# A change to a kernel

A Trainium2 kernel in raw Bass. Each change is traced through the code before it is run; then its result is given, and at the end why.

## The inputs

From the reference program:

~~~python
kernel_name = 'mk_adaln_d1_jaxref_r8_f9d887'
~~~

The reference program's inputs, by name, type and shape:

~~~text
L0_attn_x: float32 [4, 1024, 256]
L0_attn_Wq: float32 [256, 256]
L0_attn_Wk: float32 [256, 64]
L0_attn_Wv: float32 [256, 64]
L0_attn_Wout: float32 [256, 256]
L0_ffn_gate_w: float32 [64, 256]
L0_ffn_gate_bias: float32 [64]
L0_ffn_w1: float32 [64, 64, 256]
L0_ffn_w2: float32 [64, 256, 64]
L0_ffn_shared_up: float32 [256, 256]
L0_ffn_shared_down: float32 [256, 256]
L0_c: float32 [4, 256]
L0_wmod: float32 [256, 1536]
~~~

## The kernel

This version passes the check below. Parts that the changes do not touch are left out, as marked.

~~~python
from contextlib import ExitStack
import numpy as np
import concourse.bass as bass
from concourse import mybir
F32 = mybir.dt.float32
BF16 = mybir.dt.bfloat16
F32R = mybir.dt.float32r
ALU = mybir.AluOpType
ACT = mybir.ActivationFunctionType
AX = mybir.AxisListType
P = 128
B, T, C = 4, 1024, 256
NT = T // P
CK = C // P
# ... lines 15 to 17 left out
QKV = (NH + 2 * NKV) * HD
HALF = HD // 2
PARTS = 6
KS = PARTS * HD
E, NG, TOPG, TOPK = 64, 8, 4, 6
EG = E // NG
EI = 64
SH = 256
RSF = 2.5
TH = 512
NTH = T // TH
TPH = TH // P
NSH = SH // P
NCH = E * EI // P
NQ = NSH + NCH
RING = 4
UNROLL = RING
FREE = 2
MODS = (0, 1, 3, 4)
TURNS = NCH // UNROLL
assert TURNS == NT
STEPS = NTH * NKV * NT
MASKED, SENTINEL, CHOSEN = -3.0e38, -3.2e38, 3.0e38
LN_EPS, RMS_EPS, SUM_EPS = 1e-5, 1e-6, 1e-20
def hold(eng, held, sem, value):
    eng.wait_ge(sem, value)
    eng.sem_inc(held, 1)
class Chain:
    def __init__(self, eng, sem, held, base=0, row=None, per=0):
        self.eng, self.sem, self.held, self.base, self.row, self.per = eng, sem, held, base, row, per
        self.n = 0
    def add(self, ins):
        ins.then_inc(self.sem, 1)
        self.n += 1
    def settle(self, apart=False):
        k = self.base + self.n
        if self.row is not None:
            k = self.row * self.per + k
        if apart:
            hold(self.eng, self.held, self.sem, k)
        else:
            self.eng.wait_ge(self.sem, k)
    def step(self, ins, apart=False):
        self.add(ins)
        self.settle(apart)
NP = NT // 2
# ... lines 64 to 70 stand in the diff
EARLY = 2 * C
QKV_BANKS = (3, 4)
PASSES = ((0, 0), (0, 1), (1, 0))
def tile_of(per, n, k=0):
    return n * per + (per + k)
def half_of(q, g):
    return q * NTH + (g + 1 + NTH)
# ... lines 78 to 84 stand in the diff
            return ctx.enter_context(nc.sbuf_tensor(name, shape, dt))
        def sb_under(name, shape, dt=F32):
            with nc.sbuf_tensor(name, shape, dt) as t:
                return t
        def sem(name):
            return ctx.enter_context(nc.semaphore(name))
        psum = ctx.enter_context(nc.psum_tensor("psum", [P, 8, 512], F32))
# ... lines 92 to 98 stand in the diff
        gate_parts = sb("gate_parts", [P, 2, CK, E], F32R)
        minus_half = sb("minus_half", [P, NT])
        c_sb = sb("c_sb", [P, CK, B])
        silu = sb("silu", [P, CK, B])
        modcol = sb("modcol", [P, len(MODS) * CK, B])
# ... lines 104 to 120 left out
        KT = sb("KT", [KS, NKV, T], BF16)
# ... lines 122 to 127 left out
        hid_parts = sb("hid_parts", [P, 2, 2, T], F32R)
# ... lines 129 to 134 left out
        relu_w = sb("relu_w", [P, NTH, TH])
# ... lines 136 to 140 left out
        wdense = sb("wdense", [P, NT, E])
        tmp_all = sb("tmp_all", [P, 4, 576])
        tmp = [tmp_all[:, i, :] for i in range(4)]
        w1_ring = sb("w1_ring", [P, RING, CK, P])
        w2_ring = sb("w2_ring", [P, RING, C])
        flat = probs[:, :, :, :].rearrange("p a g t -> p (a g t)")
        enc_flat = encT[:, :, :].rearrange("p k t -> p (k t)")
        wmod_sb = flat[:, 0:CK * 6 * C].rearrange("p (k n) -> p k n", k=CK)
        siluB = flat[:, CK * 6 * C:CK * 6 * C + CK * B * P].rearrange("p (k b n) -> p k b n", k=CK, b=B)
        rowtmp = enc_flat[:, 0:2 * B * C]
        wqkv_full = enc_flat[:, 2 * B * C:2 * B * C + CK * QKV].rearrange("p (k n) -> p k n", k=CK)
        gate_full = enc_flat[:, 2 * B * C + CK * QKV:2 * B * C + CK * (QKV + E)].rearrange("p (k n) -> p k n", k=CK)
        gw_ring = flat[:, 0:RING * T].rearrange("p (s t) -> p s t", s=RING)
        h_full1 = flat[:, 0:CK * 2 * P].rearrange("p (k n) -> p k n", k=CK)
# ... lines 155 to 162 stand in the diff
        x_loaded = sem("x_loaded")
        x_rest_loaded = sem("x_rest_loaded")
        tables_loaded = sem("tables_loaded")
        w_loaded = sem("w_loaded")
# ... lines 167 to 178 left out
        held_pool = sem("held_pool")
        held_sp = sem("held_sp")
        held_pe = sem("held_pe")
# ... lines 182 to 215 left out
        xn_ready = sem("xn_ready")
        xnT_ready = sem("xnT_ready")
        h_modulated = sem("h_modulated")
        hT_ready = sem("hT_ready")
# ... lines 220 to 225 stand in the diff
        wT_stored = sem("wT_stored")
        chunk_loaded = [sem(f"chunk_loaded{s}") for s in range(RING)]
        gw_loaded = [sem(f"gw_loaded{s}") for s in range(RING)]
        w1_hi = sem("w1_hi")
        w1_lo = sem("w1_lo")
        w2_hi = sem("w2_hi")
        w2_lo = sem("w2_lo")
        h_psum = sem("h_psum")
        h_relued = sem("h_relued")
        hid_ready = sem("hid_ready")
        hid_hi = sem("hid_hi")
        hid_lo = sem("hid_lo")
        weighted = sem("weighted")
# ... lines 239 to 247 left out
        def loads_before(b, i, slot):
            return b * TURNS + i if slot < 2 else b * (TURNS + 1) + i + 1
        @block.sync
        def _(sp):
            wm = wmod.rearrange("(k p) n -> p k n", p=P)
            sp.dma_start(c_sb[:, :, :], cT.rearrange("(k p) b -> p k b", p=P)).then_inc(wmod_loaded, 16)
            sp.dma_start(xs[:, 0:NT, :], x[0:T, :].rearrange("(t p) c -> p t c", p=P)).then_inc(x_loaded, 16)
            sp.dma_start(wmod_sb[:, :, 0:EARLY], wm[:, :, 0:EARLY]).then_inc(wmod_loaded, 16)
            sp.dma_start(ident[:, :], eye).then_inc(qkv_w_loaded, 16)
            sp.dma_start(wqkv_full[:, :, 0:C], wq.rearrange("(k p) n -> p k n", p=P)).then_inc(qkv_w_loaded, 16)
            sp.dma_start(wqkv_full[:, :, C:C + 64], wk.rearrange("(k p) n -> p k n", p=P)).then_inc(qkv_w_loaded, 16)
            sp.dma_start(wqkv_full[:, :, C + 64:QKV], wv.rearrange("(k p) n -> p k n", p=P)).then_inc(qkv_w_loaded, 16)
            sp.dma_start(cos_sb[:, :, :], cos.rearrange("(t p) f -> p t f", p=P)).then_inc(tables_loaded, 16)
# ... lines 261 to 267 stand in the diff
            for g in range(G):
                sp.dma_start(wout_sb[32 * g:32 * g + HD, :, :], wo[g]).then_inc(w_loaded, 16)
            sp.dma_start(xs[:, NT:B * NT, :], x[T:B * T, :].rearrange("(t p) c -> p t c", p=P)).then_inc(x_rest_loaded, 16)
            def row(b, more):
                hold(sp, held_sp, w2_lo, b * NQ + FREE)
                for q in range(NSH):
                    sp.dma_start(w1_ring[:, q + 2, :, :],
# ... lines 275 to 281 stand in the diff
                    for j in range(UNROLL):
                        hold(sp, held_sp, w2_lo, b * NQ + i * UNROLL + (NSH + j - RING + 1 + FREE))
                        hold(sp, held_sp, weighted, b * (2 * NCH) + i * (2 * UNROLL) + (2 * j + 2))
                        for k in range(2):
                            src = wT[bass.ds(i * 2 * UNROLL + (2 * j + k), 1), :].broadcast_to([EI, T])
                            sp.dma_start(gw_ring[EI * k:EI * k + EI, j, :], src).then_inc(gw_loaded[j], 16)
                        sp.dma_start(w1_ring[:, j, :, :],
                                     w1[:, bass.ds(i * UNROLL * P + j * P, P)].rearrange("(k p) n -> p k n", p=P)
                                     ).then_inc(chunk_loaded[j], 16)
                        sp.dma_start(w2_ring[:, j, :], w2[bass.ds(i * UNROLL * P + j * P, P), :]
                                     ).then_inc(chunk_loaded[j], 16)
                for h in range(2):
                    hold(sp, held_sp, row_done, b * 2 + (h + 1))
                    n = NT // 2
                    sp.dma_start(out[bass.ds(b * T + h * (T // 2), T // 2), :].rearrange("(t p) c -> p t c", p=P),
                                 xs[:, bass.ds(b * NT + h * n, n), :]).then_inc(stored, 16)
            rows(sp, row)
            hold(sp, held_sp, stored, B * 32)
        @block.tensor
        def _(pe):
            def psum_b(k):
                return psum[:, k, :].bitcast(BF16)
            def mod_columns(mods):
                for m in mods:
                    for k in range(CK):
                        o = psum[:, 0, (m * CK + k) * B:(m * CK + k + 1) * B]
                        for c in range(CK):
                            lo = MODS[m] * C + k * P
                            mm = pe.matmul(o, wmod_sb[:, c, lo:lo + P], silu[:, c, :],
                                           start=(c == 0), stop=(c == CK - 1))
                mm.then_inc(mod_cols, 1)
            def mod_gate(r, mod):
                for b in range(B):
                    o = psum[:, b // 2, (b % 2) * C:(b % 2 + 1) * C]
                    for c in range(CK):
                        mm = pe.matmul(o, siluB[:, c, b, :], wmod_sb[:, c, mod * C:(mod + 1) * C],
                                       start=(c == 0), stop=(c == CK - 1))
                mm.then_inc(mod_rows, 1)
# ... lines 320 to 322 left out
            pe.sem_inc(chunk_used, FREE)
            pe.sem_inc(h_psum, NTH)
# ... lines 325 to 327 left out
            def transpose_x(n):
                pe.wait_ge(p_xn, tile_of(1, n, 1))
                pe.wait_ge(p_mod, tile_of(1, n))
                for k in range(CK):
                    mm = pe.transpose(psum[:, 2, k * P:(k + 1) * P], xn1[:, k * P:(k + 1) * P], ident[:, :])
                mm.then_inc(p_xnT, 1)
# ... lines 334 to 336 left out
            def project_into(n, bank):
                pe.wait_ge(p_h, tile_of(1, n, 1))
                for k in range(CK):
                    for a, c in PASSES:
                        mm = pe.matmul(psum[:, bank, 0:QKV], h1_parts[:, a, k, :], wqkv_parts[:, c, k, :],
                                       start=(k == 0 and (a, c) == PASSES[0]),
                                       stop=(k == CK - 1 and (a, c) == PASSES[-1]))
                mm.then_inc(p_qkv, 1)
            def transpose_stack(bank, heads):
                for i, h in enumerate(heads):
                    mm = pe.transpose(psum_b(bank)[0:KS, i * P:(i + 1) * P],
                                      stack[:, h, :, :].rearrange("p a d -> p (a d)"), ident_b[:, :])
                mm.then_inc(p_stackT, 1)
# ... lines 350 to 369 left out
            for i in range(NT):
# ... lines 371 to 381 left out
                if i + 2 < NT:
                    transpose_x(i + 2)
                pe.wait_ge(p_copied, tile_of(3, i))
                transpose_low(i, 5)
# ... lines 386 to 392 stand in the diff
                    n = 2 * st + pair
                    if n == 2:
                        pe.wait_ge(bank_read, b * (NT // 2) + 2)
                    if n >= 3:
                        pe.wait_ge(exp_done, b * 2 * STEPS + (n - 2))
                    for k in range(2):
                        mm = pe.matmul(psum[:, 2 * (n % 3) + k, :], KT[:, kv, s * P:(s + 1) * P],
                                       QT[:, kv * G + 2 * pair + k, th * TH:(th + 1) * TH], start=True, stop=True)
                    mm.then_inc(logits_ready, 1)
                def attend(st):
# ... lines 403 to 406 left out
                    if s == 0 and st >= NT:
                        pe.wait_ge(o_copied, b * NTH * NKV + st // NT)
                    for g in range(G):
                        mm = pe.matmul(psum[32 * g:32 * g + 32, 6, :], V1[:, s, kv, :], probs[:, st % 3, g, :],
                                       start=(s == 0), stop=(s == NT - 1))
                    mm.then_inc(pv_done, 1)
                def project_out(i, kvs):
                    bank, col = (7, (i % 2) * C) if i < TPH else (i - TPH, 0)
                    for kv in kvs:
                        mm = pe.matmul(psum[:, bank, col:col + C], encT[:, kv, i * P:(i + 1) * P],
                                       wout_sb[:, kv, :], start=(kv == 0), stop=(kv == NKV - 1))
                    if kv == NKV - 1:
                        mm.then_inc(y_psum, 1)
                def transpose_pair(p, bank):
                    for ii in range(2):
                        pe.wait_ge(xn_ready, b * NT + (2 * p + ii + 1))
                        for k in range(CK):
                            mm = pe.transpose(psum[:, bank, (2 * k + ii) * P:(2 * k + ii + 1) * P],
                                              xn[:, 2 * p + ii, k * P:(k + 1) * P], ident[:, :])
                    mm.then_inc(xnT_ready, 1)
                def router(h):
                    pe.wait_ge(hT_ready, b * NP + (h + 1) * (NP // 2))
                    for k in range(CK):
                        for a, c in PASSES:
                            mm = pe.matmul(psum[0:E, 6 + h, :], gate_parts[:, a, k, :],
# ... lines 432 to 434 left out
                    mm.then_inc(logit_psum, 1)
                def transpose_scores(h):
                    hold(pe, held_pe, escore, b * 2 + (h + 1))
                    for ii in range(TPH):
                        mm = pe.transpose(psum[:, 6 + h, ii * E:(ii + 1) * E], exp_T[:, h, ii * P:(ii + 1) * P],
                                          ident[0:E, 0:E])
                    mm.then_inc(scores_psum, 1)
                pe.wait_ge(p_copied, tile_of(3, b * NT + (NT - 1), 3))
                pe.wait_ge(p_v, tile_of(1, b * NT + (NT - 1), 1))
                for st in range(STEPS + 1):
# ... lines 445 to 457 left out
                    if st == NORM_STEPS[0]:
                        pe.wait_ge(y_read, b * NT + TPH)
# ... lines 460 to 463 left out
                pe.wait_ge(enc_ready, b * ENC_ROW + (NTH * NKV - 1))
                for i in range(TPH, NT):
                    project_out(i, range(NKV - 1))
                for i in range(TPH, NT):
                    pe.wait_ge(enc_ready, b * ENC_ROW + (NTH * NKV - 1 + i - TPH + 1))
                    project_out(i, [NKV - 1])
                    if i == TPH + 1:
                        pe.wait_ge(o_copied, b * NTH * NKV + NTH * NKV)
# ... lines 472 to 476 left out
                def up_chunk(hslot, q):
                    for g in range(NTH):
                        pe.wait_ge(h_relued, half_before(q, g))
                        if g == 0:
                            pe.wait_ge(w1_lo, q + 1)
                        for k in range(CK):
                            for a, c in PASSES:
                                mm = pe.matmul(psum[:, g, :], w1_parts[:, a, hslot, k, :],
# ... lines 485 to 487 left out
                        mm.then_inc(h_psum, 1)
                def down_chunk(hslot, q, first=False):
                    for i in range(NT):
                        if i == 0:
                            pe.wait_ge(w2_lo, q + (1 + FREE))
                        if i % TPH == 0:
                            pe.wait_ge(hid_lo, half_of(q, i // TPH))
                        for a, c in PASSES:
                            mm = pe.matmul(psum[:, 4 + i // 2, (i % 2) * C:(i % 2 + 1) * C],
                                           hid_parts[:, a, hslot, i * P:(i + 1) * P], w2_parts[:, c, hslot, :],
                                           start=(first and i % 2 == 0 and (a, c) == PASSES[0]), stop=True,
                                           skip_group_check=True)
                    mm.then_inc(chunk_used, 1)
                transpose_scores(1)
                up_chunk(0, b * NQ)
                nxt = b * NT + NT
# ... lines 504 to 518 stand in the diff
                    up_chunk(0, q)
                    if second:
# ... lines 521 to 534 stand in the diff
                with pe.Fori(0, TURNS - 1) as i:
                    turn(i, more, more)
                turn(TURNS - 1, more, False)
                down_chunk(1, b * NQ + (NQ - 1))
            rows(pe, row)
        @block.scalar
        def _(act):
# ... lines 542 to 548 left out
            act.sem_inc(h_relued, NTH)
            act.sem_inc(hid_hi, NTH)
# ... lines 551 to 558 left out
            def square(n, i, bank=3):
                act.wait_ge(p_qkv, tile_of(1, n, 1))
                act.activation(V1[:, bass.ds(i, 1), :, 0:HD].squeeze(1),
                               psum[:, bank, NQK * HD:QKV].rearrange("p (k d) -> p k d", k=NKV),
                               ACT.Copy).then_inc(p_v, 1)
# ... lines 564 to 574 left out
            def copy_stack(n, k, dst, bank):
                act.wait_ge(p_stackT, tile_of(3, n, k))
                h = dst.shape[1]
                act.activation(dst, psum[:, bank, :].bitcast(BF16)[0:KS, 0:h * P].rearrange("p (h t) -> p h t", h=h),
                               ACT.Copy).then_inc(p_copied, 1)
# ... lines 580 to 606 left out
            def row(b, more):
# ... lines 608 to 631 left out
                def split_w1(hslot, slot, q, loads, first=False):
                    act.wait_ge(chunk_loaded[slot], loads * 32 + 32)
                    if not first:
                        act.wait_ge(h_psum, q * 2)
                    act.activation(w1_parts[:, 0, hslot, :, :], w1_ring[:, slot, :, :], ACT.Copy).then_inc(w1_hi, 1)
                def split_w2(hslot, slot, q, loads):
                    act.wait_ge(chunk_loaded[slot], loads * 32 + 32)
                    act.wait_ge(chunk_used, q + (FREE - 1))
                    act.activation(w2_parts[:, 0, hslot, :], w2_ring[:, slot, :], ACT.Copy).then_inc(w2_hi, 1)
                def relu(q):
                    for g in range(NTH):
# ... lines 643 to 648 stand in the diff
                        if g == 0:
                            act.wait_ge(chunk_used, q + (FREE - 1))
                        act.activation(hid_parts[:, 0, hslot, g * TH:(g + 1) * TH], hid_full[:, g, :],
                                       ACT.Copy).then_inc(hid_hi, 1)
                shared = b * (TURNS + 1)
                expose(0)
                modulate_pair(2, 4)
                split_w1(0, 2, b * NQ, shared, True)
                modulate_pair(3, 5)
                split_w1(1, 3, b * NQ + 1, shared, True)
                expose(1)
                nxt = b * NT + NT
                split_w2(0, 2, b * NQ, shared)
# ... lines 662 to 672 stand in the diff
                        q = b * NQ + i * UNROLL + (NSH + j)
                        relu(q)
                        if j < UNROLL - 1:
                            split_w1((j + 1) % 2, j + 1, q + 1, loads_before(b, i, j + 1))
                        elif not (isinstance(i, int) and i == TURNS - 1):
                            split_w1(0, 0, q + 1, loads_before(b, i + 1, 0))
                        split_w2(j % 2, j, q, loads_before(b, i, j))
                        if second and j == 0:
                            square(n, i)
                        if second and j == 2:
# ... lines 683 to 689 stand in the diff
                        copy_high(n, i)
                with act.Fori(0, TURNS - 1) as i:
                    turn(i, more, more)
                turn(TURNS - 1, more, False)
            rows(act, row)
        @block.gpsimd
        def _(pool):
# ... lines 697 to 704 left out
            pool.sem_inc(w2_lo, FREE)
            def rstd_tile(n):
                ch = Chain(pool, pool_stat_chain, held_pool, 0, n, 1)
                hold(pool, held_pool, p_stats, tile_of(1, n, 1))
                ch.step(pool.tensor_scalar(rstd1[:, :], mv1[:, 1:2], LN_EPS, None, ALU.add))
                pool.tensor_tensor(rstd1[:, :], rstd1[:, :], minus_half[:, 0:1], ALU.pow).then_inc(p_rstd, 1)
            def lo_tile(n):
                hold(pool, held_pool, p_mod, tile_of(1, n, 1))
                pool.tensor_tensor(h1_parts[:, 1, :, :], h1_full[:, :, :], h1_parts[:, 0, :, :],
                                   ALU.subtract).then_inc(p_h, 1)
            def rms_tile(n, ahead=False):
# ... lines 716 to 722 left out
                pool.tensor_scalar(rrms[:, 0:1], rrms[:, 0:1], HD ** -0.5, None, ALU.mult).then_inc(p_rrms, 1)
# ... lines 724 to 745 left out
            def row(b, more):
                ch = Chain(pool, pool_chain, held_pool, 0, b, POOL_ROW)
                for g, (lo, hi) in enumerate(NORM_GROUPS):
                    hold(pool, held_pool, stats_ready, b * 3 + (g + 1))
                    r = rstd2[:, lo:hi]
                    ch.step(pool.tensor_scalar(r, mv2[:, lo:hi, 1], LN_EPS, None, ALU.add))
                    pool.tensor_tensor(r, r, minus_half[:, lo:hi], ALU.pow).then_inc(rstd_ready, 1)
                assert ch.n == POOL_ROW
                def split_w1(hslot, slot, q):
                    hold(pool, held_pool, w1_hi, q + 1)
                    pool.tensor_tensor(w1_parts[:, 1, hslot, :, :], w1_ring[:, slot, :, :], w1_parts[:, 0, hslot, :, :],
                                       ALU.subtract).then_inc(w1_lo, 1)
                def split_w2(hslot, slot, q):
# ... lines 759 to 764 stand in the diff
                split_w1(0, 2, b * NQ)
                split_w1(1, 3, b * NQ + 1)
# ... lines 767 to 773 stand in the diff
                    for j in range(UNROLL):
                        q = b * NQ + i * UNROLL + (NSH + j)
# ... lines 776 to 789 stand in the diff
            rows(pool, row)
        @block.vector
        def _(dve):
            su = Chain(dve, dve_chain, held)
# ... lines 794 to 796 left out
            dve.sem_inc(hid_ready, NTH)
            dve.sem_inc(hid_lo, NTH)
            dve.sem_inc(weighted, 2 * RING)
# ... lines 800 to 806 left out
            def take_columns(mods, which):
                dve.wait_ge(mod_cols, which)
                lo, hi = mods[0] * CK * B, (mods[-1] + 1) * CK * B
# ... lines 810 to 813 left out
            def stats_tile(n, b=None):
                ch = Chain(dve, stat_chain, held, 0, n, 2)
                hold(dve, held, p_xn, tile_of(1, n))
                ch.add(dve.bn_stats(stats1[:, :], xs[:, bass.ds(n, 1), :].squeeze(1)))
                if b is not None:
                    hold(dve, held, p_mod, tile_of(1, n))
                    dve.tensor_copy(curmod1[:, :], modcol[:, 0:2 * CK, bass.ds(b, 1)].squeeze(2)).then_inc(mods_set, 1)
                ch.settle(apart=True)
                ch.step(dve.bn_aggr(mv1[:, :], stats1[:, :]))
                if b is not None:
                    dve.wait_ge(mods_set, b + 1)
                dve.sem_inc(p_stats, 1)
            def normalise_tile(n):
                dve.wait_ge(p_rstd, tile_of(1, n, 1))
                dve.wait_ge(p_xnT, tile_of(1, n))
                dve.tensor_scalar(xn1[:, :], xs[:, bass.ds(n, 1), :].squeeze(1), mv1[:, 0:1], rstd1[:, 0:1],
                                  ALU.subtract, ALU.mult).then_inc(p_xn, 1)
# ... lines 831 to 873 left out
            for i in range(NT):
                if i + 2 < NT:
                    stats_tile(i + 2)
                    normalise_tile(i + 2)
                rotate_tile(i, i, QKV_BANKS[i % 2])
                split_tile(i)
            dve.wait_ge(mod_rows_copied, 2)
            g = modrow[:, :, :, :].rearrange("p r b c -> p (r b c)")
            su.step(dve.tensor_scalar(rowtmp, g, 0.0, 2.0, ALU.is_ge, ALU.mult))
# ... lines 883 to 889 stand in the diff
            dve_setup = su.n
            def row(b, more):
                ch = Chain(dve, dve_chain, held, dve_setup, b, DVE_ROW)
                def xrow(i):
                    return xs[:, bass.ds(b * NT + i, 1), :].squeeze(1)
                def divide(u):
                    th, kv = u // NKV, u % NKV
                    dve.wait_ge(pv_done, b * STEPS + (u + 1) * NT)
                    dve.tensor_copy(o_sb[:, u % 2, :], psum[:, 6, :]).then_inc(o_copied, 1)
                    hold(dve, held, o_copied, b * NTH * NKV + (u + 1))
                    ch.step(dve.stream_shuffle(o_den[:, :], o_sb[:, u % 2, :], [HD] * 32))
                    w = P if u == NTH * NKV - 1 else TH
                    for a in range(0, TH, w):
                        ch.step(dve.reciprocal(o_den[:, a:a + w], o_den[:, a:a + w]))
                        dve.tensor_tensor(encT[:, kv, th * TH + a:th * TH + a + w], o_sb[:, u % 2, a:a + w],
                                          o_den[:, a:a + w], ALU.mult).then_inc(enc_ready, 1)
                def add_out(i):
                    bank, col = (7, (i % 2) * C) if i < TPH else (i - TPH, 0)
                    dve.wait_ge(y_psum, b * NT + (i + 1))
                    dve.tensor_tensor(gated_y[:, i % 2, :], psum[:, bank, col:col + C],
                                      modrow[:, 0, bass.ds(b, 1), :].squeeze(1), ALU.mult).then_inc(y_read, 1)
# ... lines 911 to 923 left out
                def normalise(g):
                    dve.wait_ge(rstd_ready, b * 3 + (g + 1))
                    for i in range(*NORM_GROUPS[g]):
                        dve.tensor_scalar(xn[:, i, :], xrow(i), mv2[:, i, 0:1], rstd2[:, i:i + 1],
                                          ALU.subtract, ALU.mult).then_inc(xn_ready, 1)
                def split_pair(p):
                    hi, lo = (hT_parts[:, a, :, 2 * p * P:2 * (p + 1) * P] for a in range(2))
                    dve.wait_ge(h_modulated, b * NP + (p + 1))
                    ch.step(dve.tensor_copy(hi, h_full[p][:, :, :]))
                    dve.tensor_tensor(lo, h_full[p][:, :, :], hi, ALU.subtract).then_inc(hT_ready, 1)
# ... lines 934 to 940 stand in the diff
                                             bias_sb[:, :].unsqueeze(1).broadcast_to([P, TPH, E]), ALU.add))
                for u in range(NTH * NKV - 1):
                    if u == NKV:
                        for i in range(TPH):
                            add_out(i)
                        norm_stats(0, TPH)
# ... lines 947 to 949 left out
                    if u == NTH * NKV - 3:
# ... lines 951 to 970 left out
                hi = tmp[0][:, 0:NT * NG * 4].rearrange("p (g e) -> p g e", e=4)
                lo = tmp[1][:, 0:NT * NG * 4].rearrange("p (g e) -> p g e", e=4)
                ch.add(dve.tensor_tensor(hi, sg[:, :, 0:4], sg[:, :, 4:8], ALU.max))
                ch.step(dve.tensor_tensor(lo, sg[:, :, 0:4], sg[:, :, 4:8], ALU.min))
                for w, off in ((2, 0), (1, 256)):
                    mn = tmp[2][:, off:off + NT * NG * w].rearrange("p (g e) -> p g e", e=w)
                    mx = tmp[2][:, 128 + off:128 + off + NT * NG * w].rearrange("p (g e) -> p g e", e=w)
                    hi2 = tmp[3][:, off:off + NT * NG * w].rearrange("p (g e) -> p g e", e=w)
                    lo2 = tmp[3][:, 128 + off:128 + off + NT * NG * w].rearrange("p (g e) -> p g e", e=w)
                    ch.add(dve.tensor_tensor(hi2, hi[:, :, 0:w], hi[:, :, w:2 * w], ALU.max))
                    ch.add(dve.tensor_tensor(mn, hi[:, :, 0:w], hi[:, :, w:2 * w], ALU.min))
# ... lines 982 to 1002 stand in the diff
                ch.step(dve.memset(cand[:, :, E:VW], SENTINEL), apart=True)
                best = tmp[0][:, 512:512 + NT * 8].rearrange("p (t k) -> p t k", t=NT)
                for i in range(NT):
                    ch.add(dve.max(best[:, i, :], cand[:, i, 0:E]))
                ch.settle()
                ch.step(dve.memset(best[:, :, TOPK:8], SENTINEL), apart=True)
                for i in range(NT):
                    ch.add(dve.match_replace(cand[:, i, :], best[:, i, :], cand[:, i, :], CHOSEN))
                ch.settle()
                ch.step(dve.scalar_tensor_tensor(out=wdense[:, :, :], in0=cand[:, :, 0:E], scalar=0.5 * CHOSEN, in1=sc3,
                                                 op0=ALU.is_ge, op1=ALU.mult))
                total = tmp[1][:, 512:512 + NT]
# ... lines 1015 to 1061 stand in the diff
                    turn(i, more, more)
                turn(TURNS - 1, more, False)
                dve.wait_ge(chunk_used, b * NQ + (NQ + FREE))
                for h in range(2):
                    for i in range(h * NT // 2, (h + 1) * NT // 2):
                        ch.step(dve.tensor_tensor(gated_y[:, i % 2, :], psum[:, 4 + i // 2, (i % 2) * C:(i % 2 + 1) * C],
                                                  modrow[:, 1, bass.ds(b, 1), :].squeeze(1), ALU.mult))
                        ch.add(dve.tensor_tensor(xrow(i), xrow(i), gated_y[:, i % 2, :], ALU.add))
                        if i % 2:
                            dve.sem_inc(bank_read, 1)
                    ch.settle()
# ... lines 1073 to 1080 left out
def kernel(L0_attn_x, L0_attn_Wq, L0_attn_Wk, L0_attn_Wv, L0_attn_Wout, L0_ffn_gate_w, L0_ffn_gate_bias,
# ... lines 1082 to 1085 left out
    arrays = {
        "x": np.asarray(L0_attn_x).reshape(B * T, C),
        "cT": np.asarray(L0_c).T,
        "wmod": L0_wmod,
        "wq": L0_attn_Wq, "wk": L0_attn_Wk, "wv": L0_attn_Wv, "wout": L0_attn_Wout,
        "gate_w": np.asarray(L0_ffn_gate_w).T,
        "gate_bias": L0_ffn_gate_bias,
        "w1": np.asarray(L0_ffn_w1).reshape(E * EI, C).T,
        "w2": np.asarray(L0_ffn_w2).transpose(0, 2, 1).reshape(E * EI, C),
        "up": np.asarray(L0_ffn_shared_up).T,
# ... lines 1096 to 1102 stand in the diff
    args = [nc.dram_tensor(k, v.shape, mybir.dt.from_np(v.dtype), kind="ExternalInput").ap()
            for k, v in arrays.items()]
    args.append(nc.dram_tensor("out", (B * T, C), F32, kind="ExternalOutput").ap())
    adaln_layer(nc, *args)
    r = run_bass_kernel_spmd(nc, [arrays], core_ids=[0])
    return r.results[0]["out"].reshape(B, T, C)
~~~

## The check

Each version is built for the chip and then run in the instruction-level simulator with its race detector on. The run must end, and the outputs must be finite and agree with the reference within bounds. A version can fail by a data race, a semaphore race, a deadlock, NaN or inf, wrong values, a read of memory that it has not written, or a refusal by the build. The simulator fills memory that was never written with NaN and refuses most reads of bytes that still belong to an earlier tile.

## Change 1, to the kernel above

~~~diff
--- before.py
+++ after.py
@@ -64,7 +64,7 @@
 ENC_ROW = NTH * NKV - 1 + TPH
 NORM_GROUPS = ((0, TPH), (TPH, TPH + 2), (TPH + 2, NT))
 NORM_STEPS = (47, 51)
-DVE_ROW = 112
+DVE_ROW = 122
 POOL_ROW = 3
 DVE_TILE = 13
 POOL_RMS, POOL_KEYS = 3, 2
@@ -78,7 +78,7 @@
 def half_before(q, g):
     return q * NTH + (g + 1)
 def adaln_layer(nc, x, cT, wmod, wq, wk, wv, wout, gate_w, gate_bias, w1, w2, up, down, cos, sin,
-                eye, before, out):
+                eye, out):
     wT = nc.dram_tensor("gate_weights_T", [E, T], F32, kind="Internal").ap()
     with ExitStack() as ctx:
         def sb(name, shape, dt=F32):
@@ -92,7 +92,6 @@
         ident = sb("ident", [P, P])
         ident_b = sb("ident_b", [P, P], BF16)
         cos_sb, sin_sb = sb("cos_sb", [P, NT, HALF]), sb("sin_sb", [P, NT, HALF])
-        before_sb = sb("before_sb", [P, NG, NG])
         bias_sb = sb("bias_sb", [P, E])
         wqkv_parts = sb("wqkv_parts", [P, 2, CK, QKV], F32R)
         wout_sb = sb("wout_sb", [P, NKV, C])
@@ -155,8 +154,8 @@
         h_full = [h_full0, h_full0, h_full0, h_full1]
         relued = flat[:, RING * T:(RING + 1) * T].rearrange("p (g t) -> p g t", g=NTH)
         hid_full = flat[:, (RING + 1) * T:(RING + 2) * T].rearrange("p (g t) -> p g t", g=NTH)
-        scores = enc_flat[:, 0:NT * E]
-        sbias = enc_flat[:, NT * E:2 * NT * E]
+        scores = relu_w[:, 0, :]
+        sbias = relu_w[:, 1, :]
         squares = o_den
         exp_T = tmp_all[:, :, :].rearrange("p a t -> p (a t)")[0:E, 0:T].rearrange("p (h t) -> p h t", h=2)
         wT_sb = tmp_all[:, :, :].rearrange("p a t -> p (a t)")[0:E, 0:T]
@@ -220,6 +219,7 @@
         logit_psum = sem("logit_psum")
         escore = sem("escore")
         scores_psum = sem("scores_psum")
+        scores_read = sem("scores_read")
         w_ready = sem("w_ready")
         wT_psum = sem("wT_psum")
         wT_copied = sem("wT_copied")
@@ -261,7 +261,6 @@
             sp.dma_start(sin_sb[:, :, :], sin.rearrange("(t p) f -> p t f", p=P)).then_inc(tables_loaded, 16)
             sp.dma_start(wmod_sb[:, :, EARLY:6 * C], wm[:, :, EARLY:6 * C]).then_inc(wmod_rest_loaded, 16)
             sp.dma_start(gate_full, gate_w.rearrange("(k p) e -> p k e", p=P)).then_inc(w_loaded, 16)
-            sp.dma_start(before_sb[:, :, :], before.unsqueeze(0).broadcast_to([P, NG, NG])).then_inc(w_loaded, 16)
             sp.dma_start(bias_sb[:, :], gate_bias.unsqueeze(0).broadcast_to([P, E])).then_inc(w_loaded, 16)
             sp.wait_ge(zeros_set, 1)
             wo = wout.rearrange("(k g h) c -> g h k c", k=NKV, g=G)
@@ -275,7 +274,7 @@
                                  up[:, q * P:(q + 1) * P].rearrange("(k p) n -> p k n", p=P)
                                  ).then_inc(chunk_loaded[q + 2], 16)
                     sp.dma_start(w2_ring[:, q + 2, :], down[q * P:(q + 1) * P, :]).then_inc(chunk_loaded[q + 2], 16)
-                hold(sp, held_sp, wT_copied, b + 1)
+                hold(sp, held_sp, wT_copied, b * 2 + 2)
                 sp.dma_start(wT, wT_sb).then_inc(wT_stored, 16)
                 hold(sp, held_sp, wT_stored, b * 16 + 16)
                 with sp.Fori(0, TURNS) as i:
@@ -386,7 +385,7 @@
                 transpose_stack(6, range(8, NH))
                 pe.wait_ge(p_krep, tile_of(1, i, 1))
                 transpose_stack(7, range(NH, NQK))
-            pe.wait_ge(w_loaded, 16 * 7)
+            pe.wait_ge(w_loaded, 16 * 6)
             def row(b, more):
                 def logits(st, pair):
                     th, kv, s = st // (NKV * NT), st // NT % NKV, st % NT
@@ -504,15 +503,17 @@
                 if more:
                     transpose_x(nxt)
                 up_chunk(1, b * NQ + 1)
+                pe.wait_ge(scores_read, b * 2 + 2)
+                down_chunk(0, b * NQ, True)
                 hold(pe, held_pe, w_ready, b + 1)
                 if more:
                     hold(pe, held_pe, p_mod, tile_of(1, nxt, 1))
                 for i in range(NT):
                     mm = pe.transpose(psum[0:E, 2 + i // TPH, (i % TPH) * P:(i % TPH + 1) * P],
                                       wdense[:, i, :], ident[:, :])
-                mm.then_inc(wT_psum, 1)
-                down_chunk(0, b * NQ, True)
-                hold(pe, held_pe, wT_copied, b + 1)
+                    if i % TPH == TPH - 1:
+                        mm.then_inc(wT_psum, 1)
+                hold(pe, held_pe, wT_copied, b * 2 + 2)
                 def turn(i, second, first):
                     q = b * NQ + i * UNROLL + NSH
                     n = nxt + i
@@ -521,14 +522,14 @@
                         project(n)
                     down_chunk(1, q - 1)
                     up_chunk(1, q + 1)
+                    if first:
+                        transpose_x(n + 1)
                     down_chunk(0, q)
                     up_chunk(0, q + 2)
                     down_chunk(1, q + 1)
                     up_chunk(1, q + 3)
                     if second:
                         transpose_low(n)
-                    if first:
-                        transpose_x(n + 1)
                     down_chunk(0, q + 2)
                     if second:
                         transpose_high(n, first)
@@ -643,6 +644,12 @@
                         act.wait_ge(h_psum, half_of(q, g))
                         act.wait_ge(hid_ready, half_before(q, g))
                         act.activation(relued[:, g, :], psum[:, g, :], ACT.Relu).then_inc(h_relued, 1)
+                def square_hid(q):
+                    for g in range(NTH):
+                        act.wait_ge(h_relued, half_of(q, g))
+                        act.wait_ge(hid_hi, half_before(q, g))
+                        act.wait_ge(hid_lo, half_before(q, g))
+                        act.activation(hid_full[:, g, :], relued[:, g, :], ACT.Square).then_inc(hid_ready, 1)
                 def split_hid(hslot, q):
                     for g in range(NTH):
                         act.wait_ge(hid_ready, half_of(q, g))
@@ -662,11 +669,15 @@
                 relu(b * NQ)
                 if more:
                     modulate_tile(nxt)
+                square_hid(b * NQ)
+                split_hid(0, b * NQ)
                 split_w2(1, 3, b * NQ + 1, shared)
-                split_hid(0, b * NQ)
                 relu(b * NQ + 1)
+                square_hid(b * NQ + 1)
                 split_w1(0, 0, b * NQ + NSH, loads_before(b, 0, 0))
                 split_hid(1, b * NQ + 1)
+                act.wait_ge(wT_psum, b * 2 + 2)
+                act.activation(wT_sb[:, TH:T], psum[0:E, 3, :], ACT.Copy).then_inc(wT_copied, 1)
                 def turn(i, second, first):
                     n = nxt + i
                     for j in range(UNROLL):
@@ -683,7 +694,7 @@
                             replicate(n)
                         if second and j == 3:
                             copy_low(n, i)
-                        if first and j == 3:
+                        if first and j == 1:
                             modulate_tile(n + 1)
                         split_hid(j % 2, q)
                     if second:
@@ -759,6 +770,12 @@
                     hold(pool, held_pool, w2_hi, q + 1)
                     pool.tensor_tensor(w2_parts[:, 1, hslot, :], w2_ring[:, slot, :], w2_parts[:, 0, hslot, :],
                                        ALU.subtract).then_inc(w2_lo, 1)
+                def split_hid(hslot, q):
+                    for g in range(NTH):
+                        hold(pool, held_pool, hid_hi, half_of(q, g))
+                        pool.tensor_tensor(hid_parts[:, 1, hslot, g * TH:(g + 1) * TH], hid_full[:, g, :],
+                                           hid_parts[:, 0, hslot, g * TH:(g + 1) * TH],
+                                           ALU.subtract).then_inc(hid_lo, 1)
                 nxt = b * NT + NT
                 if more:
                     rstd_tile(nxt)
@@ -767,7 +784,9 @@
                 split_w2(0, 2, b * NQ)
                 if more:
                     lo_tile(nxt)
+                split_hid(0, b * NQ)
                 split_w2(1, 3, b * NQ + 1)
+                split_hid(1, b * NQ + 1)
                 split_w1(0, 0, b * NQ + NSH)
                 def turn(i, second, first):
                     n = nxt + i
@@ -776,14 +795,14 @@
                         if j < UNROLL - 1 or not (isinstance(i, int) and i == TURNS - 1):
                             split_w1((j + 1) % 2, (j + 1) % RING, q + 1)
                         split_w2(j % 2, j, q)
+                        if first and j == 0:
+                            rstd_tile(n + 1)
                         if second and j == 0:
                             rms_tile(n)
                         if first and j == 1:
-                            rstd_tile(n + 1)
+                            lo_tile(n + 1)
                         if second and j == 2:
                             keys_tile(n)
-                        if first and j == 3:
-                            lo_tile(n + 1)
                 with pool.Fori(0, TURNS - 1) as i:
                     turn(i, more, more)
                 turn(TURNS - 1, more, False)
@@ -883,7 +902,7 @@
             su.step(dve.tensor_scalar(rowtmp, rowtmp, -1.0, None, ALU.add))
             su.step(dve.tensor_tensor(g, rowtmp, g, ALU.mult))
             su.step(dve.scalar_tensor_tensor(out=g, in0=g, scalar=0.25, in1=rowtmp, op0=ALU.max, op1=ALU.mult))
-            dve.wait_ge(w_loaded, 16 * 7)
+            dve.wait_ge(w_loaded, 16 * 6)
             su.step(dve.tensor_copy(gate_parts[:, 0, :, :], gate_full))
             su.step(dve.tensor_tensor(gate_parts[:, 1, :, :], gate_full, gate_parts[:, 0, :, :], ALU.subtract))
             dve.wait_ge(x_rest_loaded, 16)
@@ -934,7 +953,9 @@
                 def sigmoid(h):
                     s = slice(h * TPH * E, (h + 1) * TPH * E)
                     dve.wait_ge(scores_psum, b * 2 + (h + 1))
-                    ch.step(dve.tensor_scalar(scores[:, s], psum[:, 6 + h, 0:TPH * E], 1.0, None, ALU.add))
+                    dve.tensor_scalar(scores[:, s], psum[:, 6 + h, 0:TPH * E], 1.0, None,
+                                      ALU.add).then_inc(scores_read, 1)
+                    dve.wait_ge(scores_read, b * 2 + (h + 1))
                     ch.step(dve.reciprocal(scores[:, s], scores[:, s]))
                     ch.add(dve.tensor_tensor(sbias[:, s].rearrange("p (t e) -> p t e", t=TPH),
                                              scores[:, s].rearrange("p (t e) -> p t e", t=TPH),
@@ -982,21 +1003,21 @@
                     ch.step(dve.tensor_tensor(mx, lo[:, :, 0:w], lo[:, :, w:2 * w], ALU.max))
                     ch.step(dve.tensor_tensor(lo2, mn, mx, ALU.max))
                     hi, lo = hi2, lo2
-                gs = tmp[2][:, 512:576]
-                ch.step(dve.tensor_tensor(gs, hi.squeeze(2), lo.squeeze(2), ALU.add))
-                gs2 = gs.rearrange("p (t g) -> p t g", t=NT)
-                vi = gs2.unsqueeze(3).broadcast_to([P, NT, NG, NG])
-                vj = gs2.unsqueeze(2).broadcast_to([P, NT, NG, NG])
-                above = tmp[0][:, 0:512].rearrange("p (t i j) -> p t i j", t=NT, i=NG)
-                equal = tmp[1][:, 0:512].rearrange("p (t i j) -> p t i j", t=NT, i=NG)
-                ch.add(dve.tensor_tensor(above, vj, vi, ALU.is_gt))
-                ch.step(dve.tensor_tensor(equal, vj, vi, ALU.is_equal))
-                ch.step(dve.tensor_tensor(equal, equal, before_sb[:, :, :].unsqueeze(1).broadcast_to([P, NT, NG, NG]),
-                                          ALU.mult))
-                ch.step(dve.tensor_tensor(above, above, equal, ALU.add))
+                GW = NG + 8 - TOPG
+                gcand = tmp[0][:, 0:NT * GW].rearrange("p (t v) -> p t v", t=NT)
+                ch.add(dve.tensor_tensor(gcand[:, :, 0:NG], hi.squeeze(2).rearrange("p (t g) -> p t g", t=NT),
+                                         lo.squeeze(2).rearrange("p (t g) -> p t g", t=NT), ALU.add))
+                ch.step(dve.memset(gcand[:, :, NG:GW], SENTINEL), apart=True)
+                gbest = tmp[1][:, 512:512 + NT * 8].rearrange("p (t k) -> p t k", t=NT)
+                for i in range(NT):
+                    ch.add(dve.max(gbest[:, i, :], gcand[:, i, 0:NG]))
+                ch.settle()
+                ch.step(dve.memset(gbest[:, :, TOPG:8], SENTINEL), apart=True)
+                for i in range(NT):
+                    ch.add(dve.match_replace(gcand[:, i, :], gbest[:, i, :], gcand[:, i, :], CHOSEN))
+                ch.settle()
                 pen = tmp[3][:, 512:576].rearrange("p (t g) -> p t g", t=NT)
-                ch.step(dve.tensor_reduce(pen, above, AX.X, ALU.add))
-                ch.step(dve.tensor_scalar(pen, pen, TOPG - 0.5, MASKED, ALU.is_ge, ALU.mult))
+                ch.step(dve.tensor_scalar(pen, gcand[:, :, 0:NG], 0.5 * CHOSEN, MASKED, ALU.is_lt, ALU.mult))
                 ch.add(dve.tensor_tensor(cand[:, :, 0:E].rearrange("p t (g e) -> p t g e", g=NG),
                                          sbias.rearrange("p (t g e) -> p t g e", t=NT, g=NG),
                                          pen.unsqueeze(3).broadcast_to([P, NT, NG, EG]), ALU.add))
@@ -1015,47 +1036,40 @@
                 ch.step(dve.tensor_reduce(total, wdense[:, :, :], AX.X, ALU.add))
                 ch.step(dve.tensor_scalar(total, total, SUM_EPS, None, ALU.add))
                 ch.step(dve.reciprocal(total, total))
-                ch.step(dve.tensor_tensor(wdense[:, :, :], wdense[:, :, :], total.unsqueeze(2).broadcast_to([P, NT, E]), ALU.mult))
-                ch.step(dve.tensor_scalar(wdense[:, :, :], wdense[:, :, :], RSF, None, ALU.mult))
+                ch.step(dve.scalar_tensor_tensor(out=wdense[:, :, :], in0=wdense[:, :, :], scalar=RSF,
+                                                 in1=total.unsqueeze(2).broadcast_to([P, NT, E]),
+                                                 op0=ALU.mult, op1=ALU.mult))
                 dve.sem_inc(w_ready, 1)
-                def hidden(hslot, q, slot=None, routed=None, loads=None):
-                    if routed is not None:
-                        dve.wait_ge(gw_loaded[slot], loads)
-                        for g in range(NTH):
-                            dve.wait_ge(h_relued, half_of(q, g))
-                            dve.wait_ge(hid_ready, half_before(q, g))
-                            dve.tensor_tensor(relu_w[:, g, :], relued[:, g, :], gw_ring[:, slot, g * TH:(g + 1) * TH],
-                                              ALU.mult).then_inc(weighted, 1)
+                def hidden(hslot, q, slot, routed, loads):
+                    dve.wait_ge(gw_loaded[slot], loads)
+                    for g in range(NTH):
+                        dve.wait_ge(h_relued, half_of(q, g))
+                        dve.wait_ge(hid_ready, half_before(q, g))
+                        dve.tensor_tensor(relu_w[:, g, :], relued[:, g, :], gw_ring[:, slot, g * TH:(g + 1) * TH],
+                                          ALU.mult).then_inc(weighted, 1)
                     for g in range(NTH):
                         dve.wait_ge(hid_lo, half_before(q, g))
-                        if routed is None:
-                            dve.wait_ge(h_relued, half_of(q, g))
-                            by = relued
-                        else:
-                            dve.wait_ge(weighted, routed * 2 + (g + 1 + 2 * RING))
-                            by = relu_w
-                        dve.tensor_tensor(hid_full[:, g, :], relued[:, g, :], by[:, g, :],
+                        dve.wait_ge(weighted, routed * 2 + (g + 1 + 2 * RING))
+                        dve.tensor_tensor(hid_full[:, g, :], relued[:, g, :], relu_w[:, g, :],
                                           ALU.mult).then_inc(hid_ready, 1)
                     for g in range(NTH):
                         dve.wait_ge(hid_hi, half_of(q, g))
                         dve.tensor_tensor(hid_parts[:, 1, hslot, g * TH:(g + 1) * TH], hid_full[:, g, :],
                                           hid_parts[:, 0, hslot, g * TH:(g + 1) * TH],
                                           ALU.subtract).then_inc(hid_lo, 1)
-                dve.wait_ge(wT_psum, b + 1)
-                dve.tensor_copy(wT_sb, psum[0:E, 2:4, :].rearrange("p a t -> p (a t)")).then_inc(wT_copied, 1)
-                hidden(0, b * NQ)
-                hidden(1, b * NQ + 1)
+                dve.wait_ge(wT_psum, b * 2 + 1)
+                dve.tensor_copy(wT_sb[:, 0:TH], psum[0:E, 2, :]).then_inc(wT_copied, 1)
                 def turn(i, second, first):
                     n = nxt + i
                     for j in range(UNROLL):
                         q = b * NQ + i * UNROLL + (NSH + j)
+                        if first and j == 0:
+                            stats_tile(n + 1)
                         hidden(j % 2, q, j, b * NCH + i * UNROLL + j, b * (TURNS * 32) + i * 32 + 32)
+                        if first and j == 0:
+                            normalise_tile(n + 1)
                         if second and j == 0:
                             rotate_tile(n, i)
-                        if first and j == 0:
-                            stats_tile(n + 1)
-                        if first and j == 1:
-                            normalise_tile(n + 1)
                         if second and j == 1:
                             split_tile(n)
                 with dve.Fori(0, TURNS - 1) as i:
@@ -1096,7 +1110,6 @@
         "down": np.asarray(L0_ffn_shared_down).T,
         "cos": cos, "sin": sin,
         "eye": np.eye(P, dtype=np.float32),
-        "before": np.tril(np.ones((NG, NG), np.float32), -1),
     }
     arrays = {f"in_{k}": np.ascontiguousarray(v) for k, v in arrays.items()}
     nc = bacc.Bacc("TRN2", target_bir_lowering=False, num_devices=1)
~~~

### Trace

1. The hunks in order.
- DVE_ROW goes from 112 to 122.
- The `before` input, `before_sb` and its DMA go. The `w_loaded` waits drop from 16*7 to 16*6.
- `scores` and `sbias` move from `enc_flat` to `relu_w[:, 0, :]` and `relu_w[:, 1, :]`.
- Semaphore `scores_read` is new.
- SP waits for `wT_copied` at b*2+2.
- PE runs `down_chunk(0)` (banks 4 to 7) before the wdense transposes (banks 2, 3). `wT_psum` rises twice a row, and `transpose_x(n + 1)` moves earlier in a turn.
- ACT gains `square_hid` and the copy of bank 3 into `wT_sb[:, TH:T]`. `modulate_tile(n + 1)` moves to j == 1.
- Pool gains `split_hid`. `rstd_tile` and `lo_tile` move earlier.
- DVE: `sigmoid` counts on `scores_read`, group top-4 uses max and match_replace, the wdense scaling is fused, the shared `hidden` calls go, and only bank 2 is copied. `stats_tile` and `normalise_tile` move to j == 0.

2. Does DVE_ROW agree with the chain? `sigmoid` loses one counted step for each of two halves: -2. The old group part has gs, above, equal, equal*before, above+equal, reduce, pen = 7. The new one has 1 add, 1 memset, 8 max, 1 memset, 8 match_replace, 1 pen = 20, so +13. The two wdense steps become one: -1. The sum is +10, and 112 + 10 = 122 agrees.

3. One DMA of 16 on `w_loaded` is removed, and both printed waits fall by 16. They agree.

4. Group selection: GW = 8 + 8 - 4 = 12, so gcand takes 96 columns of `tmp[0]`. gbest lies in `tmp[1]` at 512 to 575, inside 576. Entries 4 to 7 of gbest become SENTINEL, and match_replace consumes the four SENTINEL padding columns. The four best groups become CHOSEN. `is_lt` against 0.5*CHOSEN gives 1 for the rest, times MASKED. hi and lo end in `tmp[3]` and are read before pen is written, with settles between. The memset of columns NG to GW is disjoint from the add. The values look right.

5. `scores` in `relu_w`: NT*E = 512 = TH, so the shapes fit. Who else uses `relu_w`? By name, only `hidden` on DVE. Its last reads of the previous row raise `hid_ready`, and `dve.wait_ge(chunk_used, b * NQ + (NQ + FREE))` at the row end follows from them. The new row's writes are ordered after those reads.

6. PE's `down_chunk(0, b * NQ, True)` now precedes `w_ready`. Are banks 4 to 7 free? `scores_read` at b*2+2 closes banks 6 and 7: both sigmoid reads of PSUM are done. Banks 4 and 5 hold the pairs 2 and 3 that ACT modulates. `router(1)` waits `hT_ready` for all pairs, `split_pair` waits `h_modulated`, and scores_psum follows from that router through `escore`. Those reads are complete too.

7. hid_full, hid_ready and hid_lo with the new writers, b = 0. ACT `square_hid(0)`, g = 0, waits h_relued >= 3, hid_hi >= 1 and hid_lo >= 1. The initial 2 meets the last two, and hid_ready becomes 3 and 4. ACT `split_hid(0, 0)` waits hid_ready 3, 4 and chunk_used >= 1 (initial 2), then raises hid_hi. Pool holds hid_hi >= 3, 4 and raises hid_lo to 3, 4. Can DVE's increments for q = 2 mix with ACT's? DVE waits hid_ready >= 5 and then 6 in its first loop, before it raises hid_ready to 7, and hid_lo >= 6 before its own hid_lo increments follow. The order is fixed.

8. Does PE's `down_chunk(0, 0)` progress? It needs w2_lo >= 3 (Pool `split_w2(0, 2, 0)`) and hid_lo >= 3 and 4. Both come without `w_ready`. PE then reaches the transposes after w_ready >= 1 and raises wT_psum to 1 and 2.

9. Who meets `wT_copied` >= 2 in row 0? DVE: `dve.wait_ge(wT_psum, b * 2 + 1)`, then the copy of bank 2 gives one increment. The second comes from ACT: `act.activation(wT_sb[:, TH:T], psum[0:E, 3, :], ACT.Copy).then_inc(wT_copied, 1)`. Can ACT reach that line? Its queue before it holds:
`relu(b * NQ + 1)`, `square_hid(b * NQ + 1)`, `split_w1(0, 0, b * NQ + NSH, loads_before(b, 0, 0))`, `split_hid(1, b * NQ + 1)`.

10. `relu(1)` needs h_psum from `up_chunk(1, 1)`, which PE issues ahead of everything in step 8. `square_hid(1)` needs hid_lo >= 3 and 4 from Pool, which step 7 supplies. Next, `split_w1` on ACT begins `act.wait_ge(chunk_loaded[slot], loads * 32 + 32)` with slot 0. `loads_before(0, 0, 0)` has slot < 2 and returns 0*TURNS + 0 = 0. The wait is chunk_loaded[0] >= 32.

11. Who raises chunk_loaded[0]? In SP's `row`, the shared loads use `chunk_loaded[q + 2]` with q = 0, 1: slots 2 and 3 only. Slot 0 is raised only inside `with sp.Fori(0, TURNS)` at j = 0, by two DMAs of 16. That loop stands behind `hold(sp, held_sp, wT_copied, b * 2 + 2)`, the store of `wT_sb`, and `hold(sp, held_sp, wT_stored, b * 16 + 16)`. Is there slack in the count? The threshold for the first load is exactly 32, and one trip gives exactly 32. No printed line seeds this semaphore, and its count formula leaves no room for a seed.

12. The circle closes. ACT waits at chunk_loaded[0] >= 32. SP would issue that load, but waits at wT_copied >= 2. Only DVE's increment arrives, so the value stays 1. The second increment stands behind ACT's own wait. Waits on one sequencer stop everything after them in its stream, and the Trainium skill, "PSUM — Partial Sum Buffer", calls the ScalarE queue strict FIFO, so the copy cannot pass. In the old order DVE alone supplied the single `wT_copied`, and its wait depended on no slot 0 load. The split_w1 there could sit early without harm.

13. Does any other engine free it? PE stops at `hold(pe, held_pe, wT_copied, b * 2 + 2)`. DVE goes on to `hidden(0, ...)` and stops on gw_loaded[0], which SP has not loaded. Pool stops in `split_w1(0, 0, b * NQ + NSH)` on w1_hi >= 3, which ACT has not raised. All five streams are blocked in row 0, on every schedule.

14. The turn changes (earlier `stats_tile`, `normalise_tile`, `transpose_x`, `modulate_tile`, `lo_tile`) run only after this point, so they cannot be met first. Some of their waits are in left-out lines.

15. Weighing: arithmetic, row count, PSUM reuse and semaphore ownership before the turns hold up. The circle of step 12 uses only printed lines and is certain. The forecast is a hang in the first row, before any routed expert chunk is loaded.

Verdict before the run: it deadlocks (chance of passing: 3 in 100).

### Result

The version deadlocked.

~~~text
DeadlockException: Deadlock detected!
simulate(): machine quiescent with 5 timeline(s) still parked — deadlock:
  Core 0: SP waits for ACT, ACT waits for SP.
  The program has branches, so an instruction said to be still to come may never run.
  Core 0: SP is stuck at I-90 (EventSemaphore, just before kernel.py:278): wT_copied (Sem163) is 1 and must be >= 2. ACT I-4945 (Activation, kernel.py:680) would add 1, but comes 5 instructions after I-4936, where ACT is stuck; 3 more instructions would add to it.
  Core 0: ACT is stuck at I-4936 (RegisterAlu, just before kernel.py:637): chunk_loaded0 (Sem165) is 0 and must be >= 32. SP I-141 (DMACopy, kernel.py:287) would add 16, but comes 15 instructions after I-90, where SP is stuck; 3 more instructions would add to it.
  Core 0: DVE is stuck at I-8582 (FusedRegOps, just before kernel.py:1048): gw_loaded0 (Sem169) is 0 and must be >= 32. SP I-129 (DMACopy, kernel.py:286) would add 16, but comes 11 instructions after I-90, where SP is stuck; 3 more instructions would add to it.
  Core 0: PE is stuck at I-2020 (EventSemaphore, just after kernel.py:512): wT_copied (Sem163) is 1 and must be >= 2. ACT I-4945 (Activation, kernel.py:680) would add 1, but comes 5 instructions after I-4936, where ACT is stuck; 3 more instructions would add to it.
  Core 0: PL is stuck at I-6219 (EventSemaphore, just before kernel.py:776): hid_hi (Sem180) is 4 and must be >= 5. ACT I-4898 (Activation, kernel.py:658) adds 1 on each pass of its loop, and ACT is stuck in that loop at I-4936; 39 more instructions would add to it.
~~~

## Trying a fix

Step 12 found this fault: ACT, at `chunk_loaded0` 0 of 32, holds back the copy that SP awaits at `wT_copied` 1 of 2. `split_w1(0, 0, ...)` must follow that copy; `split_hid(1, ...)` may stay ahead, since it needs no slot 0 load.

~~~diff
--- before.py
+++ after.py
@@ -675,8 +675,8 @@
                 relu(b * NQ + 1)
                 square_hid(b * NQ + 1)
-                split_w1(0, 0, b * NQ + NSH, loads_before(b, 0, 0))
                 split_hid(1, b * NQ + 1)
                 act.wait_ge(wT_psum, b * 2 + 2)
                 act.activation(wT_sb[:, TH:T], psum[0:E, 3, :], ACT.Copy).then_inc(wT_copied, 1)
+                split_w1(0, 0, b * NQ + NSH, loads_before(b, 0, 0))
                 def turn(i, second, first):
                     n = nxt + i
~~~

PE reaches both `wT_psum` increments with only shared-chunk work and `w_ready`, so ACT can copy bank 3 before any slot 0 load. SP then gets `wT_copied` 2 and loads the slot. No count changes, and Pool also takes `split_hid(1, ...)` before `split_w1(0, 0, ...)`. The risk is a second fault in the reordered turns or in left-out waits, which the hang hid; the printed turn order shows none. Chance of passing: 85 in 100.

The patched version passed the check.

The pass confirms that this order ends the deadlock; the patched version was not run on a chip. The patch cures the fault and keeps the whole change; it gives up the early place of `split_w1(0, 0, ...)`. By the printed waits the copy could instead go ahead of both calls (not run). The forecast's "only shared-chunk work and `w_ready`" is false: PE also waits for `scores_read` and, under `more`, for `p_mod`. No run tested a hunk alone.

## Why change 1 failed

The rule at work is that a wait blocks all later work of its stream; the message shows it for ACT, whose copy comes 5 instructions after the wait at which ACT is stuck. The `split_w1` call stands at the same place in the passing kernel. There DVE alone made the one increment a row, from transposes that PE issued before `down_chunk(0, b * NQ, True)`, and nothing on that path needed slot 0. The code's waits would hang a chip as well (not run).

The trace in hindsight. The cause was reached; steps 9 to 12 decided it. Three steps contain false words. Step 1, "`stats_tile` and `normalise_tile` move to j == 0": only `normalise_tile` comes from j == 1; `stats_tile` already stood at j == 0 and moves ahead of `hidden` there. Step 13, "Pool stops in `split_w1(0, 0, b * NQ + NSH)` on w1_hi >= 3": Pool meets `split_hid(1, b * NQ + 1)` first and needs hid_hi at half_of(1, 0) = 5, which holds 4, as the message says. Step 14, "run only after this point": DVE's `stats_tile(n + 1)` precedes `hidden` in turn 0, so in row 0 it comes before the gw_loaded0 wait at which DVE is parked; that `more` holds there rests on the left-out `rows`. The message settles step 11's question of a seed: chunk_loaded0 is 0. The later moves in the turns, which the failing run did not test in full, are in the patched version, which passed.

To carry over. When a completion count gains a producer on another engine, list every wait ahead of that producer in its stream and check that none needs, directly or through other engines, work which the consumer issues only after its own wait. Here the load of ring slot 0 was such work.
